# A change to a kernel

A Trainium2 kernel in raw Bass. Each change is traced through the code before it is run; then its result is given, and at the end why.

## The inputs

From the reference program:

~~~python
kernel_name = 'mk_flamingo_gated_d2_seqx_r4_4aa9a5'
~~~

The reference program's inputs, by name, type and shape:

~~~text
x: float32 [16, 256, 256]
ctx_768: float32 [16, 256, 192]
mask_BxS2_bk0: bool [16, 256]
g_xattn: float32 [2]
g_ffn: float32 [2]
L0_xattn_ln_x_g: float32 [192]
L0_xattn_ln_x_b: float32 [192]
L0_xattn_ln_l_g: float32 [256]
L0_xattn_ln_l_b: float32 [256]
L0_xattn_qn_g: float32 [64]
L0_xattn_kn_g: float32 [64]
L0_xattn_Wq: float32 [256, 256]
L0_xattn_Wkv: float32 [512, 192]
L0_xattn_Wlkv: float32 [512, 256]
L0_xattn_Wo: float32 [256, 256]
L0_xattn_bo: float32 [256]
L0_ffn_Wg: float32 [8, 256]
L0_ffn_W1: float32 [8, 352, 256]
L0_ffn_W2: float32 [8, 352, 256]
L0_ffn_W3: float32 [8, 256, 352]
L0_ffn_Ws1: float32 [352, 256]
L0_ffn_Ws2: float32 [352, 256]
L0_ffn_Ws3: float32 [256, 352]
L1_xattn_Wq: float32 [256, 256]
L1_xattn_bq: float32 [256]
L1_xattn_Wk: float32 [192, 256]
L1_xattn_bk: float32 [256]
L1_xattn_Wv: float32 [192, 256]
L1_xattn_bv: float32 [256]
L1_ffn_w_red: float32 [256, 16]
L1_ffn_wg: float32 [8, 16]
L1_ffn_W1: float32 [8, 256, 512]
L1_ffn_b1: float32 [8, 512]
L1_ffn_W2: float32 [8, 512, 256]
L1_ffn_b2: float32 [8, 256]
~~~

## The kernel

This version passes the check below. Parts that the changes do not touch are left out, as marked.

~~~python
import itertools
import numpy as np
import concourse.bass as bass
from concourse import mybir
from contextlib import ExitStack
F32 = mybir.dt.float32
F16 = mybir.dt.float16
I32 = mybir.dt.int32
U8 = mybir.dt.uint8
ALU = mybir.AluOpType
ACT = mybir.ActivationFunctionType
AX = mybir.AxisListType
ds = bass.ds
P = 128
B, S, C = 16, 256, 256
DC = 192
H, D = 4, 64
T = S // P
KC = C // P
# ... lines 20 to 111 left out
def phase_constants(nc, a, g):
    with ExitStack() as c:
# ... lines 114 to 116 left out
        with nc.Block() as block:
# ... lines 118 to 126 left out
            def _(v):
# ... lines 128 to 133 left out
                v.memset(g["headsel"][0:D, 0:1], 1.0)
                v.memset(g["padding"][:, NUMBER:NUMBER + 1], float(NTOK))
                v.memset(g["headsel"][D:P, 1:2], 1.0)
# ... lines 137 to 185 left out
class NextWeights:
# ... lines 187 to 199 left out
    def load(self, eng, i, q):
        if not isinstance(i, int) or i >= 4:
# ... lines 202 to 217 left out
def count(value):
    return max(value, 0) if isinstance(value, int) else value
def within(i, n):
    return not isinstance(i, int) or 0 <= i < n
# ... lines 222 to 230 left out
class Route:
    def __init__(self, nc, g, c, tag, K, SL, PR, RUN, rows, wg):
# ... lines 233 to 246 left out
        self.ex = sb("exps", [P, T, E + 1])
# ... lines 248 to 341 left out
    def act_exp(self, act, n):
        act.wait_ge(self.shifted_ready, n + 1)
        act.activation(self.ex[:], self.d[:], ACT.Exp).then_inc(self.exp_ready, 1)
# ... lines 345 to 443 left out
        self.after, self.part, self.more = take(self.routed, E1), take(self.routed, E1), take(E, NT)
        self.tiota, self.tf, self.jiota, self.jf = take(tiles, dt=I32), take(tiles), take(NT, dt=I32), take(NT)
        self.cnt, self.nt, self.before, self.base, self.steps = take(E), take(E), take(E1), take(E1), take(E1)
# ... lines 447 to 460 left out
        tf, jf, cnt, more, nt, before, base, steps = self.tf, self.jf, self.cnt, self.more, self.nt, self.before, self.base, self.steps
        after, part, row, ex = self.after, self.part, self.row, self.ex
# ... lines 463 to 495 left out
def phase_attn0(nc, a, g):
    NS1 = DC - P
    with ExitStack() as c:
        sb = lambda n, s, d=F32: c.enter_context(nc.sbuf_tensor(f"a0_{n}", s, d))
        pb = lambda n: c.enter_context(nc.psum_tensor(f"a0_{n}", [P, 512], F32))
# ... lines 501 to 503 left out
        PASSES = ((0, 0), (0, 1), (1, 0))
        CTX_PASSES = [(0, x, w) for x, w in PASSES] + [(1, 0, 0), (1, 0, 1)]
# ... lines 506 to 508 left out
        gains, gmax, gneg = sb("gain_rows", [P, 2, D]), sb("gain_bound", [P, 1]), sb("gain_products", [P, D])
        masku, maskf, bias = sb("mask_bytes", [P, B * T], U8), sb("mask_bias", [P, B, T]), sb("latent_bias", [P, 1])
# ... lines 511 to 516 left out
        qs, sq = sb("q_tokens", [P, T * H, D]), sb("q_squares", [P, T * H, D])
# ... lines 518 to 522 left out
        qTs = [halves(f"q_cols{p}", [P, 2, S]) for p in range(2)]
        kT = sb("k_cols", [P, 2, 2 * S])
        kTs = [halves(f"k_cols{p}", [P, 2, 2 * S]) for p in range(2)]
        va = [sb(f"v_ones{p}", [P, 4, H, D + 1]) for p in range(2)]
        pm = [sb(f"probs{i}", [P, 4, S]) for i in range(2)]
# ... lines 528 to 532 left out
        wl, wc = (x[:].rearrange("p j s -> p (j s)").rearrange("p (k c) -> p k c", k=KC) for x in pm)
        RB = [pb("front0"), pb("front1")]
        TA, TB = pb("tail_cols"), pb("tail_rows")
        SC = [pb("scores0"), pb("scores1")]
        O = [pb("out0"), pb("out1")]
        rt = Route(nc, g, c, "r0", 2, g["SL0"], g["PR0"], g["RUN0"], g["z0"], wg)
        weights, table, dummies_padded = Weights(nc, g, a, c), Table(nc, g, c, 0, [x[:].rearrange("p j s -> p (j s)") for x in (pm[0], pm[1], ksq)]), sem("dummies_padded")
# ... lines 540 to 546 left out
        scores, exps, pv = sem("scores"), sem("exps"), sem("pv")
        s2_on, s2_turned, s2_cols, s2_wo, s2_read = (sem(f"s2_{x}") for x in ("on", "turned", "cols", "wo", "read"))
        w_high, w_low, s1_high, s1_low, k_low, q_low, o_low = (sem(x) for x in ("w_high", "w_low", "s1_high", "s1_low", "k_low", "q_low", "o_low"))
        split = [(wq[:], [x[:] for x in wqs]), (wc[:, 0, :], [x[:, 0, :] for x in wcs]), (wc[0:NS1, 1, :], [x[0:NS1, 1, :] for x in wcs]),
# ... lines 551 to 553 left out
        loads = [(cols[:], a["cols0"]), (wq[:], a["wq0"].rearrange("(k p) f -> p k f", p=P)), (wo[:], a["wo0"].rearrange("(k p) f -> p k f", p=P)),
# ... lines 555 to 558 left out
                 (gains[:].rearrange("p k d -> p (k d)"), a["gains"].rearrange("(o n) -> o n", o=1).to_broadcast([P, 2 * D])),
                 (masku[:], a["mask"])]
        n_consts = 16 * len(loads)
        with nc.Block() as block:
            @block.sync
            def _(sp):
# ... lines 565 to 572 left out
                def step(n, q):
                    if within(n + 3, B):
                        load(n + 3, 1 - q)
                    if isinstance(n, int) and n == 2:
                        pad_dummies(sp, g, g["z0"], DUMMY0, dummies_padded)
                    if isinstance(n, int) and n == -3:
# ... lines 579 to 584 left out
                over_batches(sp, -3, step, B - 4)
                table.pad(sp, range(0, E, 2))
                table.finish(sp)
                rt.finish(sp, True)
                sp.wait_ge(dummies_padded, 16 * E)
            @block.gpsimd
            def _(pool):
                def rstd(m):
                    ch = Chain(pool, p1, m * P1)
                    pool.wait_ge(s1_stats, m + 1)
                    ch.link(pool.tensor_tensor(r1[:], mv[:, :, 1], g["epst"][:], ALU.add))
                    ch.link(pool.tensor_tensor(r1[:], r1[:], g["mhalf"][:, 0:4], ALU.pow))
                    ch.link(pool.tensor_tensor(r2[:], mv[:, 0:T, 1], r1[:, 0:T], ALU.mult))
                    ch.link(pool.tensor_tensor(r2[:], r2[:], r1[:, 0:T], ALU.mult))
                    ch.link(pool.tensor_tensor(r2[:], r2[:], g["epst"][:, 0:T], ALU.add))
                    ch.link(pool.tensor_tensor(r2[:], r2[:], g["mhalf"][:, 0:T], ALU.pow))
                    ch.link(pool.tensor_tensor(r1[:, 0:T], r1[:, 0:T], r2[:], ALU.mult))
                    pool.sem_inc(s1_rstd, 1)
                    assert ch.n == P1, ch.n
                def squares(m, i):
                    if i == 0:
                        pool.wait_ge(s1_ssk, count(m))
                    pool.wait_ge(freed_act, 3 * m + 2 + i)
                    pool.tensor_tensor(ksq[:, i, :], kT[:, i, :], kT[:, i, :], ALU.mult).then_inc(s1_ksq, 1)
                def q_scales(m):
                    pool.wait_ge(s1_qn, count(m))
                    pool.wait_ge(s1_ssq, m + 1)
                    pool.tensor_tensor(rq[:], ss[:, 0:8], g["mhalf"][:, 0:8], ALU.pow).then_inc(s1_rq, 1)
                def k_scales(m, p):
                    pool.wait_ge(exps, count(16 * (m - 1)))
                    pool.wait_ge(s1_ss, m + 1)
                    pool.tensor_tensor(rr[p][:], ss[:, 8:24], g["mhalf"][:, 0:16], ALU.pow).then_inc(s1_rr, 1)
                def step(n, q):
                    if within(n + 2, B):
                        rstd(n + 2)
                    if within(n + 1, B):
                        q_scales(n + 1)
                        squares(n + 1, 0)
                    if within(n - 1, B):
                        rt.pool_rstd(pool, n - 1)
                    if within(n + 1, B):
                        squares(n + 1, 1)
                        k_scales(n + 1, 1 - q)
                    if isinstance(n, int) and n == B + 1:
                        pool.wait_ge(pv, 8 * B)
                        table.pool_iotas(pool)
                    if within(n - 2, B):
                        rt.pool_scatter(pool, n - 2, q)
                    if within(n - 1, B):
                        rt.pool_z_low(pool, n - 1, 1 - q)
                over_batches(pool, -2, step)
            @block.scalar
            def _(act):
                act.wait_ge(consts_in, n_consts)
                for w, halved in split:
                    act.activation(halved[0], w, ACT.Copy, scale=WSCALE).then_inc(w_high, 1)
                act.activation(wcs[0][NS1:P, 1, :], wc[0:NS1, 1, :], ACT.Copy, scale=WSCALE).then_inc(w_high, 1)
                def front_lat_cols(m):
                    act.wait_ge(v_done, count(m))
                    act.wait_ge(s1_turned, 2 * m + 1)
                    for k in range(KC):
                        ins = act.activation(lT[:, k, :], RB[0][:, k * S:(k + 1) * S], ACT.Identity, bias=lnb[:, k:k + 1], scale=lng[:, k:k + 1])
                    ins.then_inc(s1_cols, 1)
                def front_ctx_cols(m):
                    act.wait_ge(s1_turned, 2 * m + 2)
                    for k, (o, w) in enumerate(CTX_CHUNKS):
                        ins = act.activation(cT[0:w, k, :], RB[1][0:w, k * S:(k + 1) * S], ACT.Identity, bias=cnb[0:w, k:k + 1], scale=cng[0:w, k:k + 1])
                    ins.then_inc(s1_cols, 1)
                def front_lat_high(m):
                    act.wait_ge(s1_cols, 2 * m + 1)
                    act.activation(lTs[0][:], lT[:], ACT.Copy).then_inc(s1_high, 1)
                def front_ctx_high(m):
                    act.wait_ge(s1_cols, 2 * m + 2)
                    for k, (o, w) in enumerate(CTX_CHUNKS):
                        ins = act.activation(cTs[0][0:w, k, :], cT[0:w, k, :], ACT.Copy)
                    ins.then_inc(s1_high, 1)
                def front_q_tokens(m):
                    act.wait_ge(s1_qn, count(m))
                    act.wait_ge(proj_ready, 4 * m + 1)
                    act.activation(qs[:].rearrange("p h d -> p (h d)"), RB[0][:], ACT.Copy, scale=1.0 / WSCALE).then_inc(freed_act, 1)
# ... lines 665 to 671 stand in the diff
                def front_q(m, p):
                    act.wait_ge(s1_qturned, m + 1)
                    act.activation(qTs[p][0][:].rearrange("p k s -> p (k s)"), RB[1][:], ACT.Copy, scale=gqk[:, 0:1]).then_inc(s1_qT, 1)
# ... lines 675 to 688 stand in the diff
                    act.wait_ge(s2_turned, m + 1)
                    act.activation(onTs[0][:].rearrange("p k s -> p (k s)"), TA[:], ACT.Copy).then_inc(s2_cols, 1)
                def step(n, q):
                    core, front, tail = within(n, B), within(n + 1, B), within(n - 1, B)
                    if core:
                        exps_of(n, q, 0)
                    if front:
                        front_lat_high(n + 1)
                    if core:
                        exps_of(n, q, 1)
                    if tail:
# ... lines 700 to 709 stand in the diff
                    if within(n - 2, B):
                        rt.act_exp(act, n - 2)
                    if within(n + 1, weights.parts):
                        weights.high(act, n + 1, 1 - q)
                    if front:
# ... lines 715 to 724 stand in the diff
                    if core:
                        exps_of(n, q, 7)
                    if tail:
                        rt.act_z_high(act, n - 1, 1 - q, True)
                    if isinstance(n, int) and n == -1:
                        act.wait_ge(consts_ready, 1)
                    if front:
                        front_q(n + 1, 1 - q)
                    if within(n + 2, B):
                        front_lat_cols(n + 2)
                over_batches(act, -2, step)
                table.pad(act, range(1, E, 2))
            @block.vector
            def _(v):
                def split_weights():
                    for i, (w, halved) in enumerate(split):
                        v.wait_ge(w_high, i + 1)
                        v.scalar_tensor_tensor(halved[1], w, WSCALE, halved[0], ALU.mult, ALU.subtract).then_inc(w_low, 1)
                def constants():
                    v.wait_ge(consts_in, n_consts)
                    ch = Chain(v, const_step)
                    ch.link(v.tensor_scalar(gate64[:], g["gate"][:, 0:1], 1.0 / WSCALE, None, ALU.mult))
                    ch.link(v.scalar_tensor_tensor(gqk[:], gqk[:], D ** -0.5, knraw[:], ALU.mult, ALU.mult))
                    ch.link(v.tensor_tensor(gneg[:], gains[:, 0, :], gains[:, 1, :], ALU.mult))
                    ch.link(v.tensor_reduce(gmax[:], gneg[:], AX.X, ALU.max, apply_absolute_value=True))
                    ch.link(v.tensor_scalar(bias[:], gmax[:], -(D ** 0.5), None, ALU.mult))
                    v.wait_ge(w_high, len(split) + 1)
                    v.memset(wcs[1][NS1:P, 1, :], 0.0).then_inc(w_low, 1)
                    ch.link(v.tensor_copy(maskf[:].rearrange("p b t -> p (b t)"), masku[:]))
                    ch.link(v.tensor_scalar(maskf[:], maskf[:], BIG, -BIG, ALU.mult, ALU.add))
                    ch.link(v.tensor_scalar(maskf[:], maskf[:], bias[:, 0:1], None, ALU.add))
                    ch.link(v.tensor_scalar(bo[:], bo[:], g["gate"][:, 0:1], None, ALU.mult))
                    for p in range(2):
                        ch.mark(v.memset(va[p][:, :, :, D:D + 1], 1.0))
                    ch.wait()
                    v.sem_inc(consts_ready, 3)
                chains = {}
                def pre_stats(m, p, i):
                    if i == 0:
                        chains["front"] = Chain(v, d0, m * D0)
                        v.wait_ge(landed[p], (m - p) * 16 + 32)
                        v.sem_inc(g["carried_v"], 1)
                    ch = chains["front"]
                    if i < 2:
                        ch.mark(v.bn_stats(st[:, 2 + i, :], cin[p][:, i, :]))
                    else:
                        ch.mark(v.bn_stats(st[:, i - 2, :], XRTile(g["XR"], m)[:, i - 2, :]))
                def pre_mean_var(m):
                    chains["front"].wait()
                    v.sem_inc(g["carried_v"], 1)
                    for t in range(4):
                        ins = v.bn_aggr(mv[:, t, :], st[:, t, :])
                    ins.then_inc(s1_stats, 1)
                def pre_norm(m, p, i):
                    if i == 0:
                        v.wait_ge(s1_turned, count(2 * m))
                        v.wait_ge(s1_rstd, m + 1)
                        v.sem_inc(g["carried_v"], 1)
                    if i < 2:
                        v.tensor_scalar(cn[:, i, :], cin[p][:, i, :], mv[:, 2 + i, 0:1], r1[:, 2 + i:3 + i], ALU.subtract, ALU.mult)
                    else:
                        ins = v.tensor_scalar(xn[:, i - 2, :], XRTile(g["XR"], m)[:, i - 2, :], mv[:, i - 2, 0:1], r1[:, i - 2:i - 1], ALU.subtract, ALU.mult)
                        if i == 3:
                            ins.then_inc(s1_norm, 1)
                def front_lat_low(m):
                    v.wait_ge(s1_high, 2 * m + 1)
                    v.tensor_tensor(lTs[1][:], lT[:], lTs[0][:], ALU.subtract).then_inc(s1_low, 1)
                def front_ctx_low(m):
                    v.wait_ge(s1_high, 2 * m + 2)
                    v.tensor_tensor(cTs[1][:, 0, :], cT[:, 0, :], cTs[0][:, 0, :], ALU.subtract)
                    v.tensor_tensor(cTs[0][NS1:P, 1, :], cT[0:NS1, 1, :], cTs[0][0:NS1, 1, :], ALU.subtract).then_inc(s1_low, 1)
                def front_k_low(m, p, i):
                    v.wait_ge(freed_act, 3 * m + 2 + i)
                    v.tensor_tensor(kTs[p][1][:, i, :], kT[:, i, :], kTs[p][0][:, i, :], ALU.subtract).then_inc(k_low, 1)
                def front_q_low(m, p):
                    v.wait_ge(s1_qT, m + 1)
                    v.scalar_tensor_tensor(qTs[p][1][:].rearrange("p k s -> p (k s)"), RB[1][:], gqk[:, 0:1],
                                           qTs[p][0][:].rearrange("p k s -> p (k s)"), ALU.mult, ALU.subtract).then_inc(q_low, 1)
                def tail_o_low(m):
                    v.wait_ge(s2_cols, m + 1)
                    v.tensor_tensor(onTs[1][:].rearrange("p k s -> p (k s)"), TA[:], onTs[0][:].rearrange("p k s -> p (k s)"), ALU.subtract).then_inc(o_low, 1)
                def front_squares(m, p):
# ... lines 807 to 811 left out
                    ch.mark(v.tensor_scalar(ss[:, 0:8], ss[:, 0:8], 1.0 / D, 1e-16, ALU.mult, ALU.max))
                    ch.wait()
                    v.sem_inc(s1_ssq, 1)
                def front_v(m, p, i):
                    v.tensor_scalar(va[p][:, 2 * i:2 * i + 2, :, 0:D].rearrange("p j h d -> p (j h) d"),
                                    RB[1 - i][:].rearrange("p (x d) -> p x d", d=D), 1.0 / WSCALE, None, ALU.mult).then_inc(freed_dve, 1)
                def front_sums(m):
                    ch = chains["front1"]
                    v.wait_ge(s1_rr, count(m))
                    ch.link(v.tensor_scalar(ss[:, 8:24], KSUM, 1.0 / D, 1e-16, ALU.mult, ALU.max))
                    v.sem_inc(s1_ss, 1)
                    assert ch.n == D1, ch.n
                def front_qn(m):
                    v.wait_ge(s1_qturned, count(m))
                    v.wait_ge(s1_rq, m + 1)
                    v.tensor_tensor(qn[:].rearrange("p t (h d) -> p (t h) d", d=D), qs[:], rq[:].unsqueeze(2).to_broadcast([P, 8, D]),
                                    ALU.mult).then_inc(s1_qn, 1)
                ov = [O[t][:, 0:H * (D + 1)].rearrange("p (h e) -> p h e", h=H) for t in range(T)]
                def tail_rsum(m):
                    ch = chains["tail"] = Chain(v, d2, m * D2)
                    v.wait_ge(pv, 8 * m + 8)
                    for t in range(T):
                        ch.mark(v.reciprocal(rs[:, t, :], ov[t][:, :, D]))
                def tail_on(m):
                    chains["tail"].wait()
                    v.wait_ge(s2_turned, count(m))
                    for t in range(T):
                        ins = v.tensor_tensor(on[:, t, :].rearrange("p (h d) -> p h d", h=H), ov[t][:, :, 0:D],
                                              rs[:, t, :].unsqueeze(2).to_broadcast([P, H, D]), ALU.mult)
# ... lines 841 to 850 left out
                def step(n, q):
                    front, tail = within(n + 1, B), within(n - 1, B)
                    m = n - 1
                    if isinstance(n, int) and n == -1:
                        split_weights()
                    def beside(i):
# ... lines 857 to 860 left out
                        elif front and i == 2:
# ... lines 862 to 868 left out
                        elif front and i == 9:
# ... lines 870 to 875 left out
                    if isinstance(n, int) and n == B + 1:
                        table.vector_numbers(v)
                    if isinstance(n, int) and n == -1:
                        constants()
                    if front:
# ... lines 881 to 883 left out
                    if front:
# ... lines 885 to 895 left out
                    if front:
                        front_k_low(n + 1, 1 - q, 1)
                        front_qn(n + 1)
                        v.wait_ge(pv, count(8 * n))
                        v.wait_ge(proj_ready, 4 * n + 8)
                        front_v(n + 1, 1 - q, 0)
                        v.wait_ge(s1_ssk, n + 2)
                        front_sums(n + 1)
                    if front:
                        v.wait_ge(v_done, n + 2)
                        front_v(n + 1, 1 - q, 1)
                    if within(n + 1, weights.parts):
                        weights.low(v, n + 1, 1 - q)
                    if front:
                        front_q_low(n + 1, 1 - q)
                over_batches(v, -2, step)
                table.vector_table(v)
            @block.tensor
            def _(pe):
                pe.wait_ge(consts_in, n_consts)
                ident = g["ident"]
                def turn_lat(m):
                    pe.wait_ge(s1_norm, m + 1)
                    pe.wait_ge(freed_dve, count(2 * m))
                    for k in range(KC):
                        for t in range(T):
                            ins = pe.transpose(RB[0][:, k * S + t * P:k * S + (t + 1) * P], xn[:, t, k * P:(k + 1) * P], ident[:])
                    ins.then_inc(s1_turned, 1)
                def turn_ctx(m):
                    pe.wait_ge(q_low, count(m))
                    for t in range(T):
                        for k, (o, w) in enumerate(CTX_CHUNKS):
                            ins = pe.transpose(RB[1][0:w, k * S + t * P:k * S + (t + 1) * P], cn[:, t, o:o + w], ident[:])
                    ins.then_inc(s1_turned, 1)
                def project_q(m):
                    pe.wait_ge(s1_low, 2 * m + 1)
                    for t in range(T):
                        for k in range(KC):
                            for x, w in PASSES:
                                ins = pe.matmul(RB[0][:, t * C:(t + 1) * C], lTs[x][:, k, t * P:(t + 1) * P], wqs[w][:, k, :],
                                                start=k + x + w == 0, stop=k == KC - 1 and x == 1)
                    ins.then_inc(proj_ready, 1)
                def project_k(m, i):
                    bank = RB[1 - i]
                    if i == 0:
                        pe.wait_ge(s1_low, 2 * m + 2)
                    else:
                        pe.wait_ge(freed_act, 3 * m + 1)
                    for k, x, w in CTX_PASSES:
                        pe.matmul(bank[:, 0:S], wcs[w][:, k, i * P:(i + 1) * P], cTs[x][:, k, :], start=k + x + w == 0, stop=k + w == 2)
                    for k in range(KC):
                        for x, w in PASSES:
                            ins = pe.matmul(bank[:, S:2 * S], wls[w][:, k, i * P:(i + 1) * P], lTs[x][:, k, :],
                                            start=k + x + w == 0, stop=k == KC - 1 and x == 1)
                    ins.then_inc(proj_ready, 1)
                def project_v_ctx(m):
                    pe.wait_ge(freed_act, 3 * m + 2)
                    for t in range(T):
                        for k, x, w in CTX_PASSES:
                            ins = pe.matmul(RB[1][:, t * C:(t + 1) * C], cTs[x][:, k, t * P:(t + 1) * P], wcs[w][:, k, C:2 * C],
                                            start=k + x + w == 0, stop=k + w == 2)
                    ins.then_inc(proj_ready, 1)
                def project_v_lat_key_sums(m):
                    pe.wait_ge(freed_act, 3 * m + 3)
                    for t in range(T):
                        for k in range(KC):
                            for x, w in PASSES:
                                ins = pe.matmul(RB[0][:, t * C:(t + 1) * C], lTs[x][:, k, t * P:(t + 1) * P], wls[w][:, k, C:2 * C],
                                                start=k + x + w == 0, stop=k == KC - 1 and x == 1)
                            if t + k == 2:
                                ins.then_inc(v_done, 1)
                            if t == 0 and k == 0:
                                pe.wait_ge(s1_ksq, 2 * m + 2)
                                pe.wait_ge(rt.prefix_read, count(m - 2))
                            jt = t * KC + k
                            for i in range(2):
                                ins = pe.matmul(KSUM[:, jt * 4 + i * 2:jt * 4 + i * 2 + 2], ksq[:, i, jt * P:(jt + 1) * P], g["headsel"][:], start=True, stop=True)
                    ins.then_inc(s1_ssk, 1)
                def turn_q(m):
                    pe.wait_ge(freed_dve, 2 * m + 1)
                    pe.wait_ge(s1_qn, m + 1)
                    for i in range(2):
                        for t in range(T):
# ... lines 979 to 994 stand in the diff
                    if i == 0:
                        pe.wait_ge(freed_dve, 2 * m + 2)
                        pe.wait_ge(s2_on, count(m))
                    pe.wait_ge(exps, 16 * m + 2 * i + 2)
                    for x in range(2):
                        h = 2 * pair + x
                        for t in range(T):
                            ins = pe.matmul(O[t][:, h * (D + 1):(h + 1) * (D + 1)], pm[x][:, jt, t * P:(t + 1) * P], va[p][:, jt, h, :],
                                            start=i + x == 0, stop=i + x == 8)
                    ins.then_inc(pv, 1)
                def turn_o(m):
                    pe.wait_ge(rt.cols_ready, count(m))
                    pe.wait_ge(s2_on, m + 1)
                    for k in range(KC):
                        for t in range(T):
                            ins = pe.transpose(TA[:, k * S + t * P:k * S + (t + 1) * P], on[:, t, k * P:(k + 1) * P], ident[:])
                    ins.then_inc(s2_turned, 1)
                def project_o(m):
                    pe.wait_ge(rt.logits_copied, count(m))
                    pe.wait_ge(o_low, m + 1)
                    for t in range(T):
                        for k in range(KC):
                            for x, w in PASSES:
                                ins = pe.matmul(TB[:, t * C:(t + 1) * C], onTs[x][:, k, t * P:(t + 1) * P], wos[w][:, k, :],
                                                start=k + x + w == 0, stop=k == KC - 1 and x == 1)
                    ins.then_inc(s2_wo, 1)
                def step(n, q):
                    core, front, tail = within(n, B), within(n + 1, B), within(n - 1, B)
                    m, f = n - 1, n + 1
                    if isinstance(n, int) and n == 0:
                        pe.wait_ge(consts_ready, 2)
                    if core:
                        score(n, q, 0)
                    if front:
# ... lines 1029 to 1077 stand in the diff
                    if front:
                        pe.wait_ge(s1_ss, f + 1)
                    if tail:
                        pe.wait_ge(rt.prefix_read, count(m))
                        rt.pe_logits(pe, m, TB[:, 0:T * E].rearrange("p (t e) -> p t e", t=T))
                    if core:
                        products(n, q, 7)
                    if within(n + 2, B):
                        turn_lat(n + 2)
                over_batches(pe, -2, step)
class XRTile:
    def __init__(self, xr, n):
        self.xr, self.n = xr, n
    def __getitem__(self, k):
        _, t, _ = k
        return self.xr[:, ds(self.n * T + t, 1), :].rearrange("p o c -> p (o c)")
def pad_dummies(sp, g, rows, dummy, done):
    for d in range(E):
        sp.dma_start(rows[dummy + d * P:dummy + (d + 1) * P, :], g["padding"][:, 0:rows.shape[1]]).then_inc(done, 16)
class TileExperts:
    def __init__(self, eng, name, table, n, top):
        self.eng, self.table, self.n, self.top = eng, table, n, top
        self.register = [eng.alloc_register(f"{name}{z}") for z in range(4)]
        self.looping, self.loaded = False, {}
    def at(self, i):
        return self.table[0:1, ds(i, 1)]
    def enter_loop(self, s):
        self.looping = True
        for i in (s - 2, s - 1, s):
            self.eng.reg_load(self.register[i % 4], self.at(i))
    def leave_loop(self):
        self.looping, self.loaded = False, {}
    def of(self, k):
        if self.looping:
            return bass.RuntimeValue.of_register_unchecked(self.register[(self.q + k) % 4]).with_bounds(min_val=0, max_val=self.top)
        i = self.s + k
        if i not in self.loaded:
            self.loaded[i] = self.eng.value_load(self.at(i), min_val=0, max_val=self.top)
        return self.loaded[i]
    def ahead(self):
        if self.looping:
            self.eng.reg_load(self.register[(self.q + 1) % 4], self.at(self.s + 1))
        elif within(self.s + 1, self.n):
            self.of(1)
def over_tiles(eng, step, n, experts=None, next_weights=None):
    def run(s, q, filling):
        if experts:
            experts.s, experts.q = s, q
        step(s, q, filling)
    if next_weights:
        first, end = next_weights.FIRST, next_weights.FIRST + next_weights.PIECES
        loops = [(first, end - 4, True), (end, end + (n - 3 - end) // 4 * 4, False)]
    else:
        loops = [(8, 8 + (n - 3 - 8) // 4 * 4, False)]
    at = -3
    for first, end, filling in loops:
        for s in range(at, first):
            run(s, s % 4, True)
        if experts:
            experts.enter_loop(first)
        with eng.Fori(first, end - 3, 4) as s:
            for q in range(4):
                run(s + q, q, filling)
        if experts:
            experts.leave_loop()
        at = end
    for s in range(at, n + 3):
        run(s, s % 4, True)
def phase_experts(nc, a, g, layer, out=None):
    if layer == 0:
        tiles, F, zd, yd, EW = TILES0, F0, g["z0"], g["y0"], E + 1
        wh, wl, uh, ul, NF = g["w13h"], g["w13l"], g["w2h"], g["w2l"], 2
        chunks = F0_CHUNKS
    else:
        tiles, F, zd, yd, EW = ROUTED1, F1, g["z1"], None, E
        wh, wl, uh, ul, NF = g["v1h"], g["v1l"], g["v2h"], g["v2l"], 1
        chunks = [(k * P, P) for k in range(F1 // P)]
    NCH = len(chunks)
    HW = NCH * P
    rows = zd.shape[0]
    with ExitStack() as c:
        sb = lambda n, s, d=F32: c.enter_context(nc.sbuf_tensor(f"e{layer}_{n}", s, d))
        pb = lambda n: c.enter_context(nc.psum_tensor(f"e{layer}_{n}", [P, 512], F32))
# ... lines 1161 to 1188 left out
        with nc.Block() as block:
# ... lines 1190 to 1288 left out
            def _(v):
# ... lines 1290 to 1303 left out
                def step(s, q, filling):
                    if layer == 0 and isinstance(s, int) and s == tiles:
# ... lines 1306 to 1342 left out
def phase_attn1(nc, a, g):
    with ExitStack() as c:
        sb = lambda n, s, d=F32: c.enter_context(nc.sbuf_tensor(f"a1_{n}", s, d))
        pb = lambda n: c.enter_context(nc.psum_tensor(f"a1_{n}", [P, 512], F32))
# ... lines 1347 to 1367 left out
        pm, pT = sb("probs", [P, T, S]), sb("prob_cols", [P, T, S])
        BT, BC = pb("turn"), pb("turn_ctx")
        PJ, WB = pb("proj"), pb("joint")
        SC, PT, O, R = pb("scores"), pb("prob_turn"), pb("out"), pb("route")
# ... lines 1372 to 1390 left out
        with nc.Block() as block:
            @block.sync
            def _(sp):
# ... lines 1394 to 1399 left out
                def step(n, q):
                    if within(n + 4, B):
                        load_y(n + 4, q)
                    if isinstance(n, int) and n == -4:
                        for dst, src in loads:
                            sp.dma_start(dst, src).then_inc(consts_in, 16)
                    if isinstance(n, int) and n == 2:
                        pad_dummies(sp, g, g["z1"], DUMMY1, dummies_padded)
                    if isinstance(n, int) and n == 0:
# ... lines 1409 to 1419 left out
            def _(pool):
# ... lines 1421 to 1434 left out
                def step(n, q):
# ... lines 1436 to 1439 left out
                    if isinstance(n, int) and n == -2:
# ... lines 1441 to 1444 left out
                    if isinstance(n, int) and n == B + 1:
# ... lines 1446 to 1452 left out
            def _(act):
# ... lines 1454 to 1469 left out
                def bias_q(m, p):
                    act.wait_ge(scored, count(m - 1))
                    act.wait_ge(proj_ready, 2 * m + 1)
                    for k, (o, w) in enumerate(D_CHUNKS):
                        ins = act.activation(qT[p][0:w, k, :], PJ[0:w, k * S:(k + 1) * S], ACT.Identity, bias=bqk[0:w, k:k + 1])
# ... lines 1475 to 1479 left out
                def exps(n):
                    act.wait_ge(p_turned, count(n))
                    act.wait_ge(maxed, n + 1)
                    for t in range(T):
                        ins = act.activation(pm[:, t, :], SC[:, t * S:(t + 1) * S], ACT.Exp, bias=nmax[:, t:t + 1], accum_out=esum[:, t:t + 1])
# ... lines 1485 to 1489 left out
                def step(n, q):
                    core, front, tail = within(n, B), within(n + 1, B), within(n - 1, B)
                    if isinstance(n, int) and n == -1:
                        joint_weights()
                    if front:
                        columns(n + 1, 1 - q)
                    if core:
                        exps(n)
                    if front:
                        bias_q(n + 1, 1 - q)
                    if core:
# ... lines 1501 to 1507 left out
                    if front:
# ... lines 1509 to 1512 left out
            def _(v):
# ... lines 1514 to 1540 left out
                def x2_step(m, p, i):
# ... lines 1542 to 1546 left out
                    ch, (k, t) = chains["x2"], divmod(i, T)
# ... lines 1548 to 1572 left out
                def maxima(n):
                    v.wait_ge(expd, count(n))
                    v.wait_ge(scored, n + 1)
                    v.tensor_reduce(nmax[:], SC[:].rearrange("p (t s) -> p t s", t=T), AX.X, ALU.max, negate=True).then_inc(maxed, 1)
# ... lines 1577 to 1591 left out
                def step(n, q):
                    core, front, tail = within(n, B), within(n + 1, B), within(n - 1, B)
# ... lines 1594 to 1596 left out
                    if core:
# ... lines 1598 to 1608 left out
                    if core:
                        scales(n)
                    if isinstance(n, int) and n == B + 1:
# ... lines 1612 to 1616 left out
                    if core:
                        x3(n)
                    if isinstance(n, int) and n == -3:
                        chains["router"] = router_norms()
                    if isinstance(n, int) and n == -2:
# ... lines 1622 to 1625 left out
            def _(pe):
# ... lines 1627 to 1657 left out
                def project_q(m):
                    pe.wait_ge(s1_cols, m + 1)
                    pe.wait_ge(freed_act, count(m))
                    for i, (o, w) in enumerate(D_CHUNKS):
                        for k in range(KC):
                            ins = pe.matmul(PJ[0:w, i * S:(i + 1) * S], wqk[:, k, o:o + w], lT[:, k, :], start=k == 0, stop=k == KC - 1)
                    ins.then_inc(proj_ready, 1)
# ... lines 1665 to 1669 left out
                def score(n, p):
                    pe.wait_ge(freed_act, n + 1)
                    pe.wait_ge(expd, count(n))
                    for t in range(T):
                        for k, (o, w) in enumerate(D_CHUNKS):
                            ins = pe.matmul(SC[:, t * S:(t + 1) * S], qT[p][0:w, k, t * P:(t + 1) * P], cT[p][0:w, k, :], start=k == 0, stop=k == KC - 1)
                    ins.then_inc(scored, 1)
                def turn_probs(n):
                    pe.wait_ge(rt.cols_ready, count(n - 1))
                    pe.wait_ge(expd, n + 1)
                    for j in range(T):
                        for t in range(T):
                            ins = pe.transpose(PT[:, j * S + t * P:j * S + (t + 1) * P], pm[:, t, j * P:(j + 1) * P], ident[:])
# ... lines 1683 to 1690 left out
                def step(n, q):
                    core, front, tail = within(n, B), within(n + 1, B), within(n - 1, B)
                    m = n - 1
                    if isinstance(n, int) and n == -1:
                        join_weights()
                    if front:
                        turn(n + 1, 1 - q)
                    if isinstance(n, int) and n == -1:
                        router()
                        pe.wait_ge(joint_ready, 2)
                    if core:
                        score(n, q)
# ... lines 1703 to 1705 left out
                    if front:
                        project_q(n + 1)
                    if core:
                        turn_probs(n)
                    if front:
# ... lines 1711 to 1713 left out
                    if tail:
                        pe.wait_ge(p_cols, count(min(n + 1, B) if isinstance(n, int) else n + 1))
                        rt.pe_turn(pe, m, PT[:].rearrange("p (k s) -> p k s", k=KC))
                    if core:
# ... lines 1718 to 1755 left out
~~~

## The check

Each version is built for the chip and then run in the instruction-level simulator with its race detector on. The run must end, and the outputs must be finite and agree with the reference within bounds. A version can fail by a data race, a semaphore race, a deadlock, NaN or inf, wrong values, a read of memory that it has not written, or a refusal by the build. The simulator fills memory that was never written with NaN and refuses most reads of bytes that still belong to an earlier tile.

## Change 1, to the kernel above

~~~diff
--- before.py
+++ after.py
@@ -665,7 +665,7 @@
                 def front_k(m, p, i):
                     if i == 0:
                         act.wait_ge(s1_ksq, count(2 * m))
-                        act.wait_ge(scores, count(8 * (m - 1)))
+                        act.wait_ge(scores, count(4 * (m - 1)))
                     act.wait_ge(proj_ready, 4 * m + 2 + i)
                     act.activation(kT[:, i, :], RB[1 - i][:], ACT.Copy, scale=1.0 / WSCALE)
                     act.activation(kTs[p][0][:, i, :], RB[1 - i][:], ACT.Copy, scale=1.0 / WSCALE).then_inc(freed_act, 1)
@@ -675,14 +675,14 @@
                 def exps_of(m, p, i):
                     pair, jt = divmod(i, 4)
                     act.wait_ge(pv, count(8 * m + i - 3))
-                    act.wait_ge(scores, 8 * m + i + 1)
+                    act.wait_ge(scores, 4 * m + i // 2 + 1)
                     if i == 0:
                         act.wait_ge(s1_rr, m + 1)
                     act.sem_inc(g["carried_a"], 1)
                     for x in range(2):
                         h = 2 * pair + x
                         b = maskf[:, ds(m, 1), jt] if jt < 2 else bias[:, 0:1]
-                        act.activation(pm[x][:, jt, :], SC[x][:, 0:S], ACT.Exp, bias=b,
+                        act.activation(pm[x][:, jt, :], SC[x][:, jt % 2 * S:(jt % 2 + 1) * S], ACT.Exp, bias=b,
                                        scale=rr[p][:, jt * 4 + h:jt * 4 + h + 1]).then_inc(exps, 1)
                 def tail_cols(m):
                     act.wait_ge(s2_wo, count(m))
@@ -700,10 +700,10 @@
                         tail_cols(n - 1)
                     if front:
                         front_ctx_cols(n + 1)
+                        front_ctx_high(n + 1)
                     if core:
                         exps_of(n, q, 2)
                     if front:
-                        front_ctx_high(n + 1)
                         front_q_tokens(n + 1)
                     if core:
                         exps_of(n, q, 3)
@@ -715,10 +715,10 @@
                         front_k(n + 1, 1 - q, 0)
                     if core:
                         exps_of(n, q, 4)
+                        exps_of(n, q, 5)
                     if front:
                         front_k(n + 1, 1 - q, 1)
                     if core:
-                        exps_of(n, q, 5)
                         exps_of(n, q, 6)
                     if tail:
                         rt.act_cols(act, n - 1, TA[:].rearrange("p (k s) -> p k s", k=KC))
@@ -979,16 +979,18 @@
                             ins = pe.transpose(RB[1][:, i * S + t * P:i * S + (t + 1) * P], qn[:, t, i * P:(i + 1) * P], ident[:])
                     ins.then_inc(s1_qturned, 1)
                 def score(m, p, i):
-                    pair, jt = divmod(i, 4)
-                    pe.wait_ge(exps, count(16 * m + 2 * i))
+                    pair, both = divmod(i, 2)
+                    pe.wait_ge(exps, count(16 * m + 4 * i))
                     if i == 0:
                         pe.wait_ge(q_low, m + 1)
                         pe.wait_ge(k_low, 2 * m + 2)
-                    for x, w in PASSES:
-                        for half in range(2):
-                            lo = half * D
-                            ins = pe.matmul(SC[half][:, 0:S], kTs[p][w][lo:lo + D, pair, jt * P:(jt + 1) * P],
-                                            qTs[p][x][lo:lo + D, pair, :], start=x + w == 0, stop=x == 1)
+                    for t in range(2):
+                        jt = 2 * both + t
+                        for x, w in PASSES:
+                            for half in range(2):
+                                lo = half * D
+                                ins = pe.matmul(SC[half][:, t * S:(t + 1) * S], kTs[p][w][lo:lo + D, pair, jt * P:(jt + 1) * P],
+                                                qTs[p][x][lo:lo + D, pair, :], start=x + w == 0, stop=x == 1)
                     ins.then_inc(scores, 1)
                 def products(m, p, i):
                     pair, jt = divmod(i, 4)
@@ -1029,49 +1031,39 @@
                         turn_ctx(f)
                     if tail:
                         turn_o(m)
+                    if isinstance(n, int) and n == -1:
+                        pe.wait_ge(w_low, len(split) + 1)
+                    if front:
+                        project_q(f)
                     if core:
                         score(n, q, 1)
                         products(n, q, 0)
-                    if isinstance(n, int) and n == -1:
-                        pe.wait_ge(w_low, len(split) + 1)
-                    if front:
-                        project_q(f)
-                    if core:
-                        score(n, q, 2)
                         products(n, q, 1)
                     if tail:
                         project_o(m)
-                    if core:
-                        score(n, q, 3)
+                    if front:
+                        project_k(f, 0)
+                    if core:
+                        score(n, q, 2)
                         products(n, q, 2)
-                    if front:
-                        project_k(f, 0)
-                    if core:
-                        score(n, q, 4)
                         products(n, q, 3)
                     if front:
                         project_k(f, 1)
-                    if core:
-                        score(n, q, 5)
                     if tail:
                         pe.wait_ge(s2_read, m + 1)
                     if within(n - 2, B):
                         rt.pe_prefix(pe, n - 2, TB[:, 128:128 + (T + 1) * E].rearrange("p (t e) -> p t e", t=T + 1))
-                    if core:
+                    if front:
+                        project_v_ctx(f)
+                    if core:
+                        score(n, q, 3)
                         products(n, q, 4)
-                    if front:
-                        project_v_ctx(f)
-                    if core:
-                        score(n, q, 6)
                     if tail:
                         rt.pe_turn(pe, m, TA[:].rearrange("p (k s) -> p k s", k=KC))
                     if core:
                         products(n, q, 5)
                     if front:
                         project_v_lat_key_sums(f)
-                    if core:
-                        score(n, q, 7)
-                    if front:
                         turn_q(f)
                     if core:
                         products(n, q, 6)
~~~

### Trace

1. Hunks in order.
- `front_k`: the wait on `scores` goes from `count(8 * (m - 1))` to `count(4 * (m - 1))`. It guards `kTs[p]`.
- `exps_of`: the wait becomes `4 * m + i // 2 + 1`, and the source becomes `SC[x][:, jt % 2 * S:(jt % 2 + 1) * S]`.
- ACT step: `front_ctx_high` moves ahead of `exps_of(2)`, and `exps_of(5)` moves ahead of `front_k(.., 1)`.
- `score`: four calls per batch, two `jt` each, wait `16 * m + 4 * i`, destination `SC[half][:, t * S:(t + 1) * S]`.
- PE step: scores 4 to 7 go; `project_q`, `project_k(f, 0)` and `project_v_ctx` shift relative to scores and products.

2. Index mapping. `score(i)` has `pair, both = divmod(i, 2)` and `jt = 2 * both + t`. i=0 gives pair 0 jt 0,1; i=1 pair 0 jt 2,3; i=2 pair 1 jt 0,1; i=3 pair 1 jt 2,3. `exps_of(i)` uses `divmod(i, 4)`. i=5 is pair 1 jt 1: it waits for 4m+3, so score 2 is done, and reads columns 256:512, where t=1 was written. i=7 waits for 4m+4 and reads t=1 of score 3. All eight agree.

3. Size and legality. S=256 and the bank is `[P, 512]` F32, so t=1 ends at byte 2048 exactly. Each matmul writes 256 columns. The operands keep their 64-partition slices; the two halves are separate row tiles writing separate banks.

4. Does the t=1 `start` destroy t=0? PASSES is (0,0), (0,1), (1,0), with start on the first and stop on the last. The t loop is outermost, so all three passes of t=0 on a bank finish before the t=1 start there. The Trainium skill's PSUM page says that start clears the bank's written bits and not the data. The later t=1 passes touch only columns whose bits their own first pass set. The t=0 sum is already complete, so it survives.

5. Is a bank written while ACT reads it? `score(m, i)` waits for exps 16m+4i. Each `exps_of` adds 2, so 4i means calls 0..2i-1, every reader of the two earlier tiles. For m=0 i=1 the value is 4, so `exps_of(1)` is finished. For m=5 i=3 it is 92 = 80+12, six calls. The next batch's first wait is 16(m+1). In the other direction, `scores` is incremented on the last matmul. The Trainium skill's TensorE page says that matmuls complete in program order, so both banks are complete at the increment. This closes both ways.

6. Does something else live in columns 256:512 of SC, unused before? `KSUM` is defined on a line left out. The old step issued `project_v_lat_key_sums(f)` and then `score(n, q, 7)`, and PE waited for `s1_ss` only afterwards, so DVE could read KSUM while PE wrote both SC banks. That would already be a bank collision, so KSUM is not in SC. `products(n, q, 6)` rules out O in the same way. The key sums wait for `rt.prefix_read`, and `s1_ss` is waited for before `pe_logits` writes TB, which places KSUM in TB. The Route calls name TA and TB as their banks. The suspicion closes on printed lines.

7. `front_k` guard, m=n+1: the wait is 4n, all scores of batches 0..n-1, four each. `kTs[p]` was last read by batch n-1. The old value 8n meant the same. `kT` is also read by `front_k_low(n, ..)`; `score(n, 0)` waits for k_low 2n+2, and ACT has passed `exps_of(3)` with scores 4n+2 before `front_k(n + 1, .., 0)`. Ordered.

8. `front_ctx_high(n + 1)` now lacks the earlier `exps_of(2)` wait. It writes `cTs[0]`, last read by `project_v_ctx(n)` and `front_ctx_low(n)`. `front_ctx_cols(n + 1)` just before it waits for s1_turned 2(n+1)+2, incremented by `turn_ctx(n + 1)`, which stands on PE after `project_v_ctx(n)`. The DVE reads ended at the `s1_low` increment that `project_k(n, 0)` waited for. Its own input `cT` is covered by `act.wait_ge(s1_cols, 2 * m + 2)`. Closed.

9. PE/ACT cycles in a middle step, n=5, f=6.
- score 0 lets `exps_of(0)` and `front_lat_high(6)` go. `project_q(6)` needs s1_low 13 from DVE, which needs only that high half. Nothing there needs score 1.
- score 1 waits for exps 84, that is `exps_of(0)` and `exps_of(1)`; both need score 0 and pv at most 38.
- products 0 and 1 need exps 82 and 84, already due.
- `project_o(4)` needs `o_low`, hence `tail_cols(4)`, which follows `exps_of(1)` and needs `turn_o(4)`, issued before.
- `project_k(6, 0)` needs `front_ctx_high(6)`, which now precedes `exps_of(2)`.
- score 2 waits for exps 88. `exps_of(3)` sits behind `front_q_tokens(6)`, which needs proj_ready 25 from `project_q`, already issued; `exps_of(3)` itself needs pv 40 from the previous batch.
- `project_k(6, 1)` needs freed_act 19, from `front_q_tokens`.
- `project_v_ctx(6)` needs freed_act 20, `front_k(6, .., 0)`, whose projection is issued.
- score 3 waits for exps 92. `exps_of(4)` and `(5)` need score 2 and pv 41, 42, meaning products 0 and 1, issued.
- `project_v_lat_key_sums(6)` needs `front_k(6, .., 1)`, after `exps_of(5)`. No cycle.
- `exps_of(6)` and `(7)` need score 3 and pv 43, 44, meaning products 2 and 3. `act_cols` follows `exps_of(6)`, and `pe_turn` is issued after score 3.

10. Could DVE order close a cycle through a moved block? Much of the DVE step is left out. The printed DVE waits on `pv` are 8m+8 with m=n-1 and `count(8 * n)`, both met by batch n-1. `pre_norm(n + 2)` needs s1_turned 2n+4, met by `turn_ctx(f)`, which still precedes `project_q`. `front_qn` and `front_v(.., 0)` need proj_ready 4n+8, issued before score 3. For the prefix of n-2, `act_exp(n - 2)` follows `exps_of(3)` and depends only on score 1. A hidden wait on `scores` is not visible and is not assumed.

11. Moved PSUM writers. `project_q` writes RB[0] after `s1_low`, which implies `front_lat_cols` has read it. `project_k(f, 0)` writes RB[1] after s1_low 2f+2, behind `front_ctx_cols`. `project_v_ctx` follows freed_act 3f+2. `turn_q` keeps its `freed_dve` wait. No removed score wait guarded these.

12. `pm[x][:, jt, :]` reuse: `exps_of(4)` waits for pv 8m+1, so products 0 has read jt 0. Likewise `exps_of(5)` waits for 8m+2 with products 1. Unchanged and sufficient.

13. Ends. At n=-1 only front blocks and `turn_lat(1)` run: `turn_ctx(0)`, the `w_low` wait, `project_q(0)`, then the keys. At n=0, `exps_of(0)` waits for scores 1, with pv clipped to 0. At n=15 `front` is false and four scores bring the total to 64, matching 4*15+3+1. At n=16 no core block runs.

14. Weighing. No fault was found. The riskiest new access is the t=1 half of the SC banks, closed by `pe.wait_ge(exps, count(16 * m + 4 * i))` and the increment on the last matmul. The remaining doubt is the DVE and Route waits left out. The forecast is a pass.

Verdict before the run: it passes the check (chance of passing: 88 in 100).

### Result

The version passed the check. It also gave the right result on a Trainium2 chip.

## Why change 1 passed

A near version failed with a data race:

~~~text
PsumBankConflict: PSUM bank conflict (core 0): Activation READ(a0_scores0) and the earlier PE WRITE(a0_scores0) both use PSUM bank 4, partitions 0-31, and nothing orders them: the earlier instruction is PE instruction #95 and engine Activation is only synchronized with PE instructions through #86.
Prior Instruction I-3493 :  PE Matmult out=[dt.float32@a0_scores0_set+256:[[512, 128], [1, 256]]] in=[dt.float16@a0_q_cols0_low_set:[[512, 64], [1, 256]], dt.float16@a0_k_cols0_high_set+128:[[1024, 64], [1, 128]]] start_tensor_calc=False stop_tensor_calc=True tile_size=(64, 128) tile_position=(0, 0) 
[cut]
~~~

From that version to this one (the hunks that bear on the fault; 6 others are left out):

~~~diff
--- before.py
+++ after.py
@@ -676,5 +676,5 @@
                     pair, jt = divmod(i, 4)
                     act.wait_ge(pv, count(8 * m + i - 3))
-                    act.wait_ge(scores, 8 * m + i + 1)
+                    act.wait_ge(scores, 4 * m + i // 2 + 1)
                     if i == 0:
                         act.wait_ge(s1_rr, m + 1)
@@ -980,14 +980,16 @@
                     ins.then_inc(s1_qturned, 1)
                 def score(m, p, i):
-                    pair, jt = divmod(i, 4)
-                    pe.wait_ge(exps, count(16 * m + 2 * (i - 1)))
+                    pair, both = divmod(i, 2)
+                    pe.wait_ge(exps, count(16 * m + 4 * i))
                     if i == 0:
                         pe.wait_ge(q_low, m + 1)
                         pe.wait_ge(k_low, 2 * m + 2)
-                    for x, w in PASSES:
-                        for half in range(2):
-                            lo = half * D
-                            ins = pe.matmul(SC[half][:, i % 2 * S:(i % 2 + 1) * S], kTs[p][w][lo:lo + D, pair, jt * P:(jt + 1) * P],
-                                            qTs[p][x][lo:lo + D, pair, :], start=x + w == 0, stop=x == 1)
+                    for t in range(2):
+                        jt = 2 * both + t
+                        for x, w in PASSES:
+                            for half in range(2):
+                                lo = half * D
+                                ins = pe.matmul(SC[half][:, t * S:(t + 1) * S], kTs[p][w][lo:lo + D, pair, jt * P:(jt + 1) * P],
+                                                qTs[p][x][lo:lo + D, pair, :], start=x + w == 0, stop=x == 1)
                     ins.then_inc(scores, 1)
                 def products(m, p, i):
~~~

The two tiles of one score call share a PSUM bank: `SC[half][:, t * S:(t + 1) * S]`. The danger is PE writing columns 256:512 while ACT reads columns 0:256. The PSUM skill page states the rule: two engines on one bank and quadrant collide even at disjoint columns.

Both directions close in the code. `pe.wait_ge(exps, count(16 * m + 4 * i))` holds a score until all 2i earlier `exps_of` calls of the batch have finished. `act.wait_ge(scores, 4 * m + i // 2 + 1)` holds ACT until the last matmul of both tiles, because `ins.then_inc(scores, 1)` follows the `t` loop.

The near version treated the halves as two slots. It wrote `i % 2 * S` and waited only for `16 * m + 2 * (i - 1)`, while ACT waited for `8 * m + i + 1`. For m=0, i=1 the PE wait was 0, so score 1 could write columns 256:512 while `exps_of(0)` read the same bank. The message shows that: a PE write to `a0_scores0_set+256`, an unordered Activation read, bank 4, and ACT synchronized only through #86 against #95. The read is likely the Exp of `exps_of(0)`; the message does not print it.

The t=1 `start` leaves the finished t=0 sum intact, since the skill says that it clears bits and not data.

The trace in hindsight. The forecast was right. Step 5 decided it, with step 2 for the indices and step 4 for the `start` flag. Step 10 is false where it says "`front_qn` and `front_v(.., 0)` need proj_ready 4n+8": `front_qn(n + 1)` stands before that wait and waits for `s1_qturned` and `s1_rq`; only `front_v` is behind it. The cycle argument survives. Step 10 also overstates when it says that `act_exp(n - 2)` "depends only on score 1": `act_exp` has its own wait on `shifted_ready`, whose increment is left out. Step 6 places KSUM in TB from two waits, but its definition is left out and the step does not exclude TA; the exclusion of SC does hold from the old order. Step 10 also leaves hidden DVE waits open; the passing run settles that none of them deadlocks here.

To carry over. When two tiles are packed into one PSUM bank, check that the writer waits for every reader of the whole bank and that the reader waits for the last write to it; disjoint columns do not separate two engines.
